# A change to a kernel

A Trainium2 kernel in raw Bass. Each change is traced through the code before it is run; then its result is given, and at the end why.

## The inputs

From the reference program:

~~~python
kernel_name = 'mk_gnn_resnorm_d4_gnn_r8_8fa63c'
~~~

The reference program's inputs, by name, type and shape:

~~~text
x: float32 [6250, 128]
src: int32 [106250]
dst: int32 [106250]
edge_attr_128: float32 [106250, 128]
edge_attr_16: float32 [106250, 16]
edge_attr_64: float32 [106250, 64]
L0_gnn_eps: float32 [4]
L0_gnn_W1: float32 [4, 128, 128]
L0_gnn_b1: float32 [4, 128]
L0_gnn_bn1_g: float32 [4, 128]
L0_gnn_bn1_b: float32 [4, 128]
L0_gnn_W2: float32 [4, 128, 128]
L0_gnn_b2: float32 [4, 128]
L0_gnn_bn2_g: float32 [4, 128]
L0_gnn_bn2_b: float32 [4, 128]
L0_gnn_obn_g: float32 [4, 128]
L0_gnn_obn_b: float32 [4, 128]
L0_gnn_ln_g: float32 [128]
L0_gnn_ln_b: float32 [128]
L0_gnn_fp_W1: float32 [128, 256]
L0_gnn_fp_b1: float32 [256]
L0_gnn_fp_ln1_g: float32 [256]
L0_gnn_fp_ln1_b: float32 [256]
L0_gnn_fp_W2: float32 [256, 128]
L0_gnn_fp_b2: float32 [128]
L0_gnn_fp_ln2_g: float32 [128]
L0_gnn_fp_ln2_b: float32 [128]
L1_gnn_W_S_w: float32 [128, 128]
L1_gnn_W_S_b: float32 [128]
L1_gnn_W_T_w: float32 [128, 128]
L1_gnn_W_T_b: float32 [128]
L1_gnn_T_w: float32 [128, 64]
L1_gnn_T_b: float32 [128]
L2_gnn_We: float32 [16, 128]
L2_gnn_be: float32 [128]
L2_gnn_W1: float32 [4, 128, 128]
L2_gnn_b1: float32 [4, 128]
L2_gnn_W2: float32 [4, 128, 128]
L2_gnn_b2: float32 [4, 128]
L2_gnn_gamma: float32 [4, 128]
L2_gnn_beta: float32 [4, 128]
L3_gnn_WQ: float32 [128, 128]
L3_gnn_WK: float32 [128, 128]
L3_gnn_WV: float32 [128, 128]
L3_gnn_WE: float32 [128, 128]
L3_gnn_bn_gamma: float32 [128]
L3_gnn_bn_beta: float32 [128]
~~~

## The kernel

This version passes the check below. Parts that the changes do not touch are left out, as marked.

~~~python
from contextlib import ExitStack
import numpy as np
import concourse.bass as bass
from concourse import mybir
F32, I32, U8, U16 = mybir.dt.float32, mybir.dt.int32, mybir.dt.uint8, mybir.dt.uint16
BF16 = mybir.dt.bfloat16
ALU, ACT = mybir.AluOpType, mybir.ActivationFunctionType
PE_E, DVE_E, SP_E = mybir.EngineType.PE, mybir.EngineType.DVE, mybir.EngineType.SP
ds = bass.ds
N, E, D = 6250, 106250, 128
P = 128
LAYERS = 4
# ... lines 13 to 20 left out
RING = 4
# ... lines 22 to 24 left out
NT = 125
# ... lines 26 to 28 left out
UNIT = 4
GSLOTS = P * UNIT
GROUPS = ((E + (UNIT - 1) * NTILES * NTILES) // UNIT + NTILES * (P - 1)) // P + 1
# ... lines 32 to 34 left out
GROUPS = TRIPS * Q
# ... lines 36 to 136 left out
        self.eng, self.sem, self.n, self.base, self.k = eng, sem, 0, None, 0
# ... lines 138 to 145 left out
    def link(self, ins):
        self.mark(ins)
        self.wait()
    def trip(self, i, per):
        self.base, self.k = self.n + i * per, 0
    def leave(self, trips, per):
        assert self.k == per, (self.k, per)
        self.n, self.base = self.n + trips * per, None
def program(nc, A):
    ctx = ExitStack()
    with ctx:
# ... lines 157 to 189 left out
        iota = sb("iota", [P, P])
# ... lines 191 to 200 left out
        ps = ctx.enter_context(nc.psum_tensor("ps", [P, 8, 512], F32))
# ... lines 202 to 229 left out
        tiles_of_e = part_of_big([P, 2, COLS])
        tile_f = {w: tiles_of_e[:, k, :] for k, w in enumerate("ds")}
        oh_e = part_of_big([P, RING * PER * BKT]).bitcast(BF16)\
            .rearrange("p (r t k b) -> p r t k b", r=RING, t=2, k=PER)
        prod = part_of_big([P, PER, 2, BKT])
        look = part_of_big([P, PER, 2])
        rank_e = part_of_big([P, PER])
        unit_i = part_of_big([P, PER]).bitcast(I32)
        same = part_of_big([P, PER, PER * P])
        earlier = part_of_big([P, PER * P])
        lower = earlier[:, (PER - 1) * P:]
        before = part_of_big([P, P])
        ones = part_of_big([P, P])
        tab = part_of_big([BKT, 2, 2 * BKT])
        turned_e = part_of_big([BKT, 2, PER * P])
        tile_b = part_of_big([BKT, RING, PER * P // 4]).bitcast(U8)
        key_b = part_of_big([P, RING, PER * P // 2]).bitcast(U16)
        a16_w = part_of_big([A16_4, PER, D])
        assert at[0] <= NA * NODES_PAD
        blank = part_of_big([P, UNIT, REC], RE * NODES_PAD)
        attr_t = part_of_big([P, RING, PER * P])
        a16_t = gath[0:A16_4, 0:RING, 0:P]
        key_i = {w: part_of_big([P, COLS]).bitcast(I32) for w in "ds"}
        key_f = part_of_big([P, COLS])
        assert at[0] <= 5 * NODES_PAD
        rec_r = part_of_big([P, RING, PER, REC], XT * NODES_PAD)
        bucket = part_of_big([P, COLS])
        assert at[0] <= HT * NODES_PAD
        small = gath[:, 4:8, :].rearrange("p a b -> p (a b)")
        sm_at = [0]
        def of_small(shape):
            n = int(np.prod(shape[1:]))
            v = small[0:shape[0], sm_at[0]:sm_at[0] + n]
            sm_at[0] += n
            assert sm_at[0] <= 4 * MSG_W
            return v if len(shape) == 2 else v.rearrange("p (a b) -> p a b", a=shape[1])
        hist_u, hist_in, pre = (of_small([BKT, 2, BKT]) for _ in range(3))
        base_u = of_small([BKT, 2, BKT])
        quad, some, blank_f = (of_small([BKT, BKT]) for _ in range(3))
        groups_of = of_small([BKT, 2])
        start_of = of_small([BKT, 2])
        groups_b = of_small([BKT, 2, P])
        starts_row = of_small([P, 2, BKT])
        le = of_small([P, BKT])
        col_part = of_small([P, GCOLS])
        tiles_f = of_small([P, 2, GCOLS])
        last_f = of_small([1, BKT])
        trash_at = of_small([P, 1])
        blank_at = sb("blank_at", [BKT, BKT], I32)
        tiles_i = sb("tiles_i", [P, 5, GCOLS], I32)
        oh_h = onehot[:, :, :].rearrange("p a b -> p (a b)")[:, 0:2 * 2 * HB * BKT]\
            .rearrange("p (r t k b) -> p r t k b", r=2, t=2, k=HB)
        keys_t = gath[:, 0, 0:P].bitcast(U16).rearrange("p (b e) -> p b e", b=2)
        dst_tiles_t = gath[:, 0, P:P + P // 2].bitcast(U8).rearrange("p (b e) -> p b e", b=2)
        src_v = gath[:, 1:3, :].rearrange("p a b -> p (a b)")[:, 0:COLS].bitcast(I32)
        meta_in = part_of_big([P, GROUPS, UNIT, 4], HT * NODES_PAD).bitcast(I32)
        pair = part_of_big([P, GROUPS, 2], AC * NODES_PAD).bitcast(I32)
        group_at = part_of_big([P, GROUPS]).bitcast(I32)
        pair_to = part_of_big([P, GROUPS]).bitcast(I32)
        pair_blank = row_b[:, 0:2, :].rearrange("p a b -> p (a b)")[:, 0:GROUPS * 8].bitcast(I32)\
            .rearrange("p (g w) -> p g w", w=2)
        att_re = part_of_big([P, Q // 2, UNIT * REC], RE * NODES_PAD)
        att_gath = gath[:, :, :].rearrange("p r f -> p (r f)")[:, 0:(Q // 2 - 1) * UNIT * REC]\
            .rearrange("p (r w) -> p r w", w=UNIT * REC)
        assert UNIT * REC <= R_AT["v_b2"]
        def att_slot(q):
            if q < Q // 2:
                return att_re[:, q, :]
            return att_gath[:, q - Q // 2, :] if q < Q - 1 else rows[:, 0:UNIT * REC]
        ea_r = part_of_big([P, Q, MSG_W], HT * NODES_PAD)
        assert at[0] <= NA * NODES_PAD
        upper = big[:, :].bitcast(BF16).rearrange("p (n t) -> p n t", t=2)[:, :, 1]
        REST, LOW = HT * NODES_PAD - EARLY, AC * NODES_PAD - EARLY
        hots_t = onehot[:, :, :].bitcast(BF16)[:, :, 0:GSLOTS]
        kv_r = part_of_big([P, RING, PER, 2 * D], NA * NODES_PAD)
        eh_r = part_of_big([P, RING, PER, D])
        node_f = weights[:, 0:GROUPS * UNIT]
        oht_r = weights[:, GROUPS * UNIT:GROUPS * UNIT + 2 * GSLOTS].rearrange("p (r k e) -> p r k e", r=2, k=PER)
        assert GROUPS * UNIT + 2 * GSLOTS <= W_AT["ws"]
        vs_r = gath[:, :, :].rearrange("p r f -> p (r f)")[:, 0:RING * PER * SUMS_W]\
# ... lines 310 to 315 stand in the diff
        keys_in, vals_in, loaded = sem("keys_in"), sem("vals_in"), sem("loaded")
        consts, pool_step = sem("consts"), sem("pool_step")
        dve_chain, score_chain = sem("dve_chain"), sem("score_chain")
        blank_made, zeroed, tail_blank = sem("blank_made"), sem("zeroed"), sem("tail_blank")
        keys_made, keys_turned, keys_kept, keys_out = sem("keys_made"), sem("keys_turned"), sem("keys_kept"), sems("keys_out", 2)
        hist_hot, hist_read = sem("hist_hot"), sem("hist_read")
        table_step, table_sums = sem("table_step"), sem("table_sums")
        rows_made, rows_moved = sem("rows_made"), sem("rows_moved")
        last_blank, unit_blank = sem("last_blank"), sem("unit_blank")
        pair_hot, turned, ranked = (sem(k) for k in ("pair_hot", "turned", "ranked"))
        run_ready, tab_kept, look_ready, looked = (sem(k) for k in ("run_ready", "tab_kept", "look_ready", "looked"))
        placed, rec_mm, rec_ready = sem("placed"), sem("rec_mm"), sem("rec_ready")
        att_in, att2_in, key_in, rec_out = sems("att_in"), sems("att2_in"), sems("key_in"), sems("rec_out")
        tile_in = sems("tile_in")
        meta_loaded = sems("meta_loaded", PIECES)
        pair_made, pair_out, rows_out, src_in = sem("pair_made"), sem("pair_out"), sem("rows_out"), sem("src_in")
        pair_in, words_made = sem("pair_in"), sem("words_made")
        stored, gathered, ea_in = (sems(k, Q) for k in ("stored", "gathered", "ea_in"))
        row_in = sems("row_in", 2 * Q // RING)
        row_hot, rows_mm, evicted = sem("row_hot"), sem("rows_mm"), sem("evicted")
        row_spread = sem("row_spread")
        rest_made, low_cut = sem("rest_made"), sem("low_cut")
        onehot_ready, seg_done, seg_added = sem("onehot_ready"), sem("seg_done"), sem("seg_added")
        msg_sum, msg_ready = sem("msg_sum"), sem("msg_ready")
        distances = sem("distances")
        attn_ready, score_ready, exp_done = sem("attn_ready"), sem("score_ready"), sem("exp_done")
        q_hot, q_rows = sem("q_hot"), sem("q_rows")
        divided = sem("divided")
        kv_in, eh_in = sems("kv_in"), sems("eh_in")
        attn_hot, attn_sums = sem("attn_hot"), sem("attn_sums")
        q_row_in = sems("q_row_in", Q)
        hidden_full, hidden_free = sem("hidden_full"), sem("hidden_free")
        added = sem("added")
        ln_fifth = sem("ln_fifth")
        mm_full, mm_free = sem("mm_full"), sem("mm_free")
        act_blk = sem("act_blk")
        var_ready, std_ready = sem("var_ready"), sem("std_ready")
        stat_ready = sem("stat_ready")
        ln_part = sem("ln_part")
        io_done = sem("io_done")
        fifth_stored = sem("fifth_stored")
        block = ctx.enter_context(nc.Block())
        def without_upper(dve, src, dst, k):
            src, dst = (slice(b + k * FIFTH_W, b + (k + 1) * FIFTH_W) for b in (src, dst))
            return dve.tensor_tensor(big[0:NT, dst], big[0:NT, src], upper[0:NT, src], ALU.subtract)
        cuts = [0]
        def cut(dve, src, k):
            without_upper(dve, src * NODES_PAD, REST, k).then_inc(rest_made, 1)
            cuts[0] += 1
            dve.wait_ge(rest_made, cuts[0])
            without_upper(dve, REST, LOW, k).then_inc(low_cut, 1)
        def walk(eng, **mine):
            seen = {}
            stage = [0]
            def do(kind, *args):
                names = [kind, (kind, args[0])] if kind == "edges" else [kind]
                if kind in ("linear", "to_nat", "to_t", "linear_nat", "norm_linear", "norm_out", "conv", "attend") \
                        or (kind == "layer_norm" and args[5] is not None):
                    names.append("blocks")
                if kind == "layer_norm" and args[2] is not None:
                    names.append("scaled")
                if kind in ("norm_linear", "norm_out", "norm_apply"):
                    names.append("applied")
                if kind == "load_x" or kind == "linear_nat" and args[4]:
                    names.append("io")
                if kind == "layer_norm" and args[6]:
                    names.append("io_fifths")
                if kind in ("layer_norm", "attend", "norm_linear", "norm_apply") \
                        or (kind == "linear" and args[4] is not None):
                    names.append("norms")
                n = {x: seen.get(x, 0) for x in names}
                if kind in mine:
                    if stage[0]:
                        eng.wait_ge(stage_done, stage[0])
                    mine[kind](n, *args)
                stage[0] += 1
                for x in names:
                    seen[x] = seen.get(x, 0) + 1
            network(do)
            return stage[0]
# ... lines 396 to 412 left out
        def _(sp):
            def setup(n):
# ... lines 415 to 423 left out
                sp.dma_start(rec_units[SURE * P:UNITS + P, :].rearrange("(g p) w -> p g w", p=P),
                             blank.rearrange("p j w -> p (j w)").unsqueeze(1)
                             .to_broadcast([P, GROUPS + 1 - SURE, UNIT * REC])).then_inc(tail_blank, 16)
# ... lines 427 to 430 left out
            def prepare():
# ... lines 432 to 439 left out
                sp.dma_start(tile_at[:, :, :], tile_row.rearrange("a k p -> a (k p)")[:, 0:GROUPS].unsqueeze(0))\
# ... lines 441 to 485 left out
            def edges(n, way, l):
# ... lines 487 to 490 left out
                def lap(i, first, last):
                    for h in range(2):
                        for q in range(Q):
                            g = i * (2 * Q) + h * Q + q
                            sp.wait_ge(evicted, base + g + 1)
# ... lines 496 to 538 left out
        def _(pool):
            def setup(n):
                pool.iota(iota[:, :], [[1, P]], base=0, channel_multiplier=0,
                          allow_small_or_imprecise_dtypes=True).then_inc(consts, 1)
                pool.iota(part[:, :], [[0, 1]], base=0, channel_multiplier=1,
# ... lines 544 to 575 left out
            def metadata(n):
                pool.iota(pair[:, :, 1], [[P, GROUPS]], base=0, channel_multiplier=1).then_inc(pool_step, 1)
                pool.iota(group_at, [[P, GROUPS]], base=0, channel_multiplier=0).then_inc(pool_step, 1)
# ... lines 579 to 612 left out
        def _(pe):
# ... lines 614 to 670 left out
            def edges(n, way, l):
                _, nat_row, _, _ = own[way]
                base, laps_before = n["edges"] * GROUPS, n["edges"] * TRIPS
                def rows_of(i, first, last):
                    at_ = tiles_of(PE_E, nat_row, i * Q, Q)
                    for q in range(Q):
                        g, r = i * Q + q, q % RING
                        pe.wait_ge(row_hot, base + g + 1)
                        if not (first and q < RING):
                            pe.wait_ge(evicted, base + g - RING + 1)
# ... lines 681 to 688 left out
                def sums(i, first, last):
                    for q in range(Q):
# ... lines 691 to 698 left out
                        for j in range(UNIT):
                            if way == "attr":
                                x = att_slot(q)[:, j * REC + AT_EA:j * REC + AT_EA + D + AX]
                                ins = pe.matmul(ps[0:NT, RING + r, 0:D + AX], hots[:, r, j, :], x,
                                                start=j == 0, stop=j == UNIT - 1)
                            else:
                                ins = pe.matmul(ps[:, RING + r, 0:NT], unit_ring[:, q, j, :], hots[:, r, j, :],
# ... lines 706 to 708 left out
            def attn(n):
# ... lines 710 to 715 left out
                def sums(g, q):
                    pe.wait_ge(attn_hot, g + 1)
                    pe.wait_ge(attn_ready, g + 1)
                    for k in range(PER):
                        last = pe.matmul(ps[0:NT, q, 0:SUMS_W], hots[:, q, k, :], vs_r[:, q, k, :],
# ... lines 721 to 834 left out
        def _(act):
# ... lines 836 to 887 left out
            def edges(n, way, l):
# ... lines 889 to 894 left out
                def keep_rows(i, first, last):
                    for h in range(2):
                        for q in range(Q):
# ... lines 898 to 900 left out
                            act.activation(unit_ring[:, q, :, :], ps[:, q % RING, :].rearrange("p (k f) -> p k f", f=D),
                                           ACT.Copy).then_inc(evicted, 1)
# ... lines 903 to 918 left out
            def attn(n):
                def one_hots(g, q, wait):
                    if wait:
                        act.wait_ge(attn_sums, g - RING + 1)
                    for k in range(PER):
                        last = act.activation(hots[:, q, k, :], iota[:, 0:NT], ACT.Abs, scale=-1.0,
# ... lines 925 to 927 left out
                    act.activation(hots[:, q, :, :], hots[:, q, :, :], ACT.Relu, bias=one[:, 0:1], scale=-1.0)\
# ... lines 929 to 1058 left out
        def _(dve):
            ch, sch = Chain(dve, dve_chain), Chain(dve, score_chain)
            def setup(n):
# ... lines 1062 to 1073 left out
                dve.tensor_copy(blank[:, :, AT_META + 3].bitcast(I32), trash_at.to_broadcast([P, UNIT])).then_inc(blank_made, 1)
                dve.nop(nofuse=True).then_inc(stage_done, 1)
            def buckets(n):
# ... lines 1077 to 1086 left out
                def trip(i, first):
                    for r in range(2):
                        if not first:
                            dve.wait_ge(hist_read, 2 * i + r - 1)
                        for k, w in enumerate("ds"):
                            last = dve.tensor_tensor(
                                oh_h[:, r, k, :, :], iota[:, 0:BKT].unsqueeze(1).to_broadcast([P, HB, BKT]),
                                tile_f[w][:, ds((2 * i + r) * HB, HB)].unsqueeze(2).to_broadcast([P, HB, BKT]), ALU.is_equal)
# ... lines 1095 to 1127 left out
                ch.mark(dve.tensor_scalar(tiles_i[:, 4, :], tiles_f[:, 0, :], -1.0, float(SUMS_W), ALU.add, ALU.mult))
                ch.link(dve.tensor_tensor(last_f[:, :], starts_row[0:1, 0, :], ps[0:1, 4, 128:128 + BKT], ALU.add))
                ch.link(dve.tensor_scalar(last_f[:, :], last_f[:, :], -1.0, 0.0, ALU.add, ALU.max))
                dve.tensor_scalar(last_at[:, :], last_f[:, :], float(P), None, ALU.mult).then_inc(rows_made, 1)
                tr = trash_at[0:BKT, 0:1]
                ch.mark(dve.tensor_scalar(some[:, :], hist_u[:, 0, :], 1.0, None, ALU.min))
                ch.link(dve.scalar_tensor_tensor(blank_f[:, :], hist_u[:, 0, :], -1.0, base_u[:, 0, :], ALU.add, ALU.add))
                ch.link(dve.tensor_scalar(blank_f[:, :], blank_f[:, :], tr, None, ALU.subtract))
                ch.link(dve.tensor_tensor(blank_f[:, :], blank_f[:, :], some[:, :], ALU.mult))
                ch.mark(dve.tensor_scalar(blank_at[:, :], blank_f[:, :], tr, None, ALU.add))
                dve.wait_ge(table_sums, 3)
                for k in range(2):
                    last = dve.tensor_tensor(tab[:, k, BKT:2 * BKT], ps[0:BKT, 6, 0:BKT], base_u[:, 0, :], ALU.subtract)
                ch.link(last)
                dve.wait_ge(vals_in, 16)
                dve.tensor_copy(meta_e[:, :, 0], src_v).then_inc(stage_done, 1)
            def scatter(n):
                dve.wait_ge(loaded, 16 * (5 + PER))
                ch.link(dve.tensor_scalar(eps1[:, :], rows[:, R_AT["eps"]:R_AT["eps"] + LAYERS], 1.0, None, ALU.add))
                def hot(g, q, fresh):
                    if not fresh:
                        dve.wait_ge(run_ready, g - RING + 2)
                    dve.tensor_tensor(oh_e[:, q, :, :, :],
                                      iota[:, 0:BKT].unsqueeze(1).unsqueeze(1).to_broadcast([P, 2, PER, BKT]),
                                      tiles_of_e[:, :, ds(g * PER, PER)].unsqueeze(3).to_broadcast([P, 2, PER, BKT]),
                                      ALU.is_equal).then_inc(pair_hot, 1)
                def turn(g, q, trip, fresh):
                    dve.wait_ge(tile_in[q], 16 * (trip + 1))
                    if not fresh:
                        dve.wait_ge(look_ready, g - 1)
                    dve.tensor_scalar(turned_e[:, q % 2, :], tile_b[:, q, :], part[0:BKT, 0:1], None, ALU.is_equal)\
                       .then_inc(turned, 1)
                def lap(i, first, last_lap):
                    ch.trip(i, 4 * RING)
                    for q in range(RING):
                        g = i * RING + q
                        if first and q == 0:
                            hot(0, 0, True)
                            hot(1, 1, True)
                            turn(0, 0, 0, True)
                        if not (last_lap and q >= RING - 2):
                            hot(g + 2, (q + 2) % RING, first and q < 2)
                        if not (last_lap and q == RING - 1):
                            turn(g + 1, (q + 1) % RING, i + (q + 1) // RING, first and q == 0)
                        dve.wait_ge(key_in[q], 16 * (i + 1))
                        for k in range(PER):
                            last = dve.scalar_tensor_tensor(same[:, k, 0:(k + 1) * P], key_b[:, q, 0:(k + 1) * P],
                                                            bucket[:, ds(g * PER + k, 1)], earlier[:, (PER - 1 - k) * P:],
                                                            ALU.is_equal, ALU.mult, accum_out=rank_e[:, k:k + 1])
                        last.then_inc(ranked, 1)
                        dve.wait_ge(look_ready, g + 1)
                        dve.tensor_tensor(prod, ps[:, 3 * (q % 2), 0:PER * 2 * BKT].rearrange("p (k t b) -> p k t b", k=PER, t=2),
                                          oh_e[:, q, 1, :, :].unsqueeze(2).to_broadcast([P, PER, 2, BKT]), ALU.mult)\
                           .then_inc(looked, 1)
                        dve.wait_ge(looked, g + 1)
                        ch.link(dve.tensor_reduce(look.rearrange("p k t -> p (k t)"), prod.rearrange("p k t b -> p (k t) b"),
                                                  mybir.AxisListType.X, ALU.add))
                        dve.wait_ge(ranked, g + 1)
                        if not first:
                            dve.wait_ge(rec_out[q], 16 * PER * i)
                        ch.link(dve.tensor_tensor(idx_ring[:, q, :], look[:, :, 0], rank_e[:, :], ALU.add))
                        ch.link(dve.tensor_single_scalar(unit_i[:, :], idx_ring[:, q, :], 2, ALU.arith_shift_right))
                        ch.mark(dve.tensor_tensor(rec_r[:, q, :, AT_META + 3].bitcast(I32), unit_i[:, :], look[:, :, 1], ALU.add))
                        ch.wait()
                        dve.nop(nofuse=True).then_inc(placed, 1)
                laps(dve, LOADS, lap)
                ch.leave(LOADS, 4 * RING)
            def metadata(n):
                pair_b = pair.rearrange("p g w -> p (g w)").bitcast(U8).rearrange("p (g w) -> p g w", w=8)
                for k in range(PIECES):
                    g = slice(k * PGROUPS, (k + 1) * PGROUPS)
                    s = slice(k * PGROUPS * UNIT, (k + 1) * PGROUPS * UNIT)
                    dve.wait_ge(meta_loaded[k], 16 * UNIT)
                    ch.link(dve.tensor_copy(unit_at["d"][:, g], meta_in[:, g, 0, 3]))
                    if k == 0:
                        dve.wait_ge(pool_step, 5)
                    ch.link(dve.scalar_tensor_tensor(pair_to[:, g], unit_at["d"][:, g], float(UNITS), group_at[:, g],
                                                     ALU.is_ge, ALU.mult))
                    ch.mark(dve.tensor_tensor(pair_to[:, g], pair_to[:, g], unit_at["d"][:, g], ALU.add))
                    dve.tensor_copy(pair_b[:, g, 0:UNIT], meta_in[:, g, :, 1])
# ... lines 1208 to 1213 stand in the diff
            def edges(n, way, l):
                _, _, w, sum_row = own[way]
                base, laps_before = n["edges"] * GROUPS, n["edges"] * TRIPS
                SETS = 2 * Q // RING
                def row_here(i, k):
                    dve.wait_ge(row_in[k], 16 * (n["edges"] * (TRIPS // 2) + i + 1))
                def spread(k):
                    words = row_b[:, k, :].bitcast(I32)
                    dve.stream_shuffle(words, words, [0] * 32).then_inc(row_spread, 1)
                def row_hots(i, first, last):
                    for h in range(2):
                        for q in range(Q):
                            k = (h * Q + q) // RING
                            if q % RING == 0:
                                dve.wait_ge(row_spread, n["edges"] * (GROUPS // RING) + i * SETS + k + 1)
                            g, r = i * (2 * Q) + h * Q + q, q % RING
                            if not (first and h == 0 and q < RING):
                                dve.wait_ge(rows_mm, base + g - RING + 1)
                            more = q % RING == 1 and not (last and k == SETS - 1)
                            if more:
                                row_here(i + (k + 1) // SETS, (k + 1) % SETS)
                            dve.tensor_scalar(hots_t[0:NT, r, :].rearrange("p (j u) -> p j u", u=P),
                                              row_b[0:NT, k, q % RING * GSLOTS:(q % RING + 1) * GSLOTS]
                                              .rearrange("p (u j) -> p j u", j=UNIT), part[0:NT, 0:1], None,
                                              ALU.is_equal).then_inc(row_hot, 1)
                            if more:
                                spread((k + 1) % SETS)
                if n["edges"] == 0:
                    for b in (REST, LOW):
                        dve.memset(big[0:NT, b + NTILES * D:b + BKT * D], 0.0)
                    for k in range(FIFTHS):
                        cut(dve, NA, k)
                row_here(0, 0)
                spread(0)
                laps(dve, TRIPS // 2, row_hots)
                dve.wait_ge(rows_mm, base + GROUPS)
                if way == "sum":
                    dve.tensor_scalar(T(AC), T(XT), eps1[:, l:l + 1], None, ALU.mult)
                elif way == "msg":
                    dve.tensor_copy(T(AC), T(XT))
                else:
                    dve.memset(T(AC), 0.0)
                    dve.memset(T(HT, NODES_PAD), 0.0)
                ch.link(dve.memset(T(AC, NODES_PAD)[:, N:], 0.0))
# ... lines 1258 to 1264 stand in the diff
                    dve.wait_ge(gathered[q], 16 * (laps_before + i + 1))
                    dve.wait_ge(ea_in[q], 16 * (n["edges", way] * TRIPS + i + 1))
                    dve.tensor_tensor(gath[:, q, :], gath[:, q, :], ea_r[:, q, :], ALU.add).then_inc(msg_sum, 1)
                def add(g, r, at_, first):
                    dve.wait_ge(seg_done, base + g + 1)
                    if not first:
                        dve.wait_ge(seg_added, base + g)
                    if way == "attr":
                        a, z = (big[0:NT, ds(at_ + b * NODES_PAD, w_)] for b, w_ in ((AC, D), (HT, AX)))
                        dve.tensor_tensor(a, a, ps[0:NT, RING + r, 0:D], ALU.add)
                        ins = dve.tensor_tensor(z, z, ps[0:NT, RING + r, D:D + AX], ALU.add)
                    else:
                        a = big[:, ds(at_ + AC * NODES_PAD, NT)]
                        ins = dve.tensor_tensor(a, a, ps[:, RING + r, 0:NT], ALU.add)
                    ins.then_inc(seg_added, 1)
                if w == "s":
                    dve.wait_ge(src_in, 16 * 3)
                one_hots(0, 0, True)
                one_hots(1, 1, True)
                if way == "msg":
                    dve.tensor_tensor(nat(NA), nat(NA), row(("v_b2", l)).unsqueeze(1).to_broadcast([NT, NTILES, D]),
                                      ALU.add)
                    message(0, 0)
                    message(0, 1)
                def lap(i, first, last):
                    at_ = tiles_of(DVE_E, sum_row, i * Q, Q)
                    for q in range(Q):
                        g = i * Q + q
                        if not (last and q >= Q - 2):
                            one_hots(g + 2, (q + 2) % RING, first and q < 2)
                        if way == "msg" and not (last and q >= Q - 2):
                            message(i + (q + 2) // Q, (q + 2) % Q)
                        add(g, q % RING, at_[q], first and q == 0)
                laps(dve, TRIPS, lap)
                dve.wait_ge(seg_added, base + GROUPS)
                dve.nop(nofuse=True).then_inc(stage_done, 1)
            def attn_prep(n):
                dve.memset(big[0:NT, RE * NODES_PAD + NTILES * D:(RE + 1) * NODES_PAD], 0.0)
                dve.tensor_copy(node_f, node["d"][:, :]).then_inc(stage_done, 1)
            def attn(n):
                lag = 3
                ch.link(dve.memset(big[:, HT * NODES_PAD:HT * NODES_PAD + BKT * SUMS_W], 0.0))
                def q_one_hots(i, q):
                    dve.wait_ge(q_row_in[q], 16 * (i + 1))
                    dve.tensor_scalar(oht_r[0:NT, q % 2, :, :],
                                      row_b[0:NT, q // RING, q % RING * GSLOTS:(q % RING + 1) * GSLOTS]
                                      .rearrange("p (u j) -> p j u", j=UNIT), part[0:NT, 0:1], None,
                                      ALU.is_equal).then_inc(q_hot, 1)
                def quads(q):
                    return gath[:, 6 + q % 2, :].rearrange("p (k f) -> p k f", f=D)
                def add(g, q, at_):
                    dve.wait_ge(attn_sums, g + 1)
                    ch.wait()
                    a = big[0:NT, ds(at_ + HT * NODES_PAD, SUMS_W)]
                    ch.mark(dve.tensor_tensor(a, a, ps[0:NT, q, 0:SUMS_W], ALU.add))
                def times_q(g, trip, q):
                    dve.wait_ge(kv_in[q], 16 * PER * trip)
                    dve.wait_ge(q_rows, g + 1)
                    sch.mark(dve.tensor_tensor(quads(q), kv_r[:, q, :, 0:D],
                                               ps[:, 6 + q % 2, :].rearrange("p (k f) -> p k f", f=D), ALU.mult))
                def times_eh(trip, q):
                    dve.wait_ge(eh_in[q], 16 * trip)
                    sch.wait()
                    sch.mark(dve.tensor_tensor(quads(q), quads(q), eh_r[:, q, :, :], ALU.mult))
                def head_sums(q):
                    sch.wait()
                    sch.mark(dve.tensor_reduce(heads[:, q, :], gath[:, 6 + q % 2, :].rearrange("p (h d) -> p h d", d=DH),
                                               mybir.AxisListType.X, ALU.add))
                def clamp(q):
                    sch.wait()
                    dve.tensor_scalar(heads[:, q, :], heads[:, q, :], -5.0 * DH ** 0.5, 5.0 * DH ** 0.5,
                                      ALU.max, ALU.min).then_inc(score_ready, 1)
                def times_scores(g, q):
                    dve.wait_ge(exp_done, g + 1)
                    dve.tensor_tensor(vs_r[:, q, :, 0:D].rearrange("p k (h d) -> p k h d", d=DH),
                                      kv_r[:, q, :, D:2 * D].rearrange("p k (h d) -> p k h d", d=DH),
                                      vs_r[:, q, :, D:SUMS_W].unsqueeze(3).to_broadcast([P, PER, HEADS, DH]),
                                      ALU.mult).then_inc(attn_ready, 1)
                def lap(i, first, last):
                    ch.trip(i, Q)
                    sch.trip(i, 3 * Q)
                    if not first:
                        ch.k -= lag
                        at_ = tiles_of(DVE_E, ATT_D, i * Q - lag, Q)
                    else:
                        at_ = (0,) * lag + tuple(tiles_of(DVE_E, ATT_D, 0, Q - lag))
                    for q in range(Q):
                        g, r, trip = i * Q + q, q % RING, i * (Q // RING) + q // RING + 1
                        times_q(g, trip, r)
                        if not (last and q >= Q - 2):
                            q_one_hots(i + (q + 2) // Q, (q + 2) % Q)
                        times_eh(trip, r)
                        head_sums(r)
                        clamp(r)
                        if not (first and q == 0):
                            times_scores(g - 1, (q - 1) % RING)
                        if not (first and q < lag):
                            add(g - lag, (q - lag) % RING, at_[q])
# ... lines 1363 to 1445 left out
            def linear_nat(n, terms, w, bias, dst, tab):
                base = n["blocks"] * NBLK
                with dve.Fori(0, SWEEPS) as i:
                    for s in range(SLOTS_PS):
# ... lines 1450 to 1454 left out
                        else:
                            ins = dve.tensor_tensor(d.rearrange("p (t w) -> p t w", w=w),
                                                    p_.rearrange("p (t w) -> p t w", w=w),
                                                    row(bias, w).unsqueeze(1).to_broadcast([NT, 2, w]), ALU.add)
# ... lines 1459 to 1462 left out
            def layer_norm(n, b, w, g, h, relu, to, tab, have, then_cut=False):
# ... lines 1464 to 1485 left out
                for i in range(5):
# ... lines 1487 to 1492 left out
                    ch.link(dve.tensor_tensor(x, x, row(g, w).unsqueeze(1).to_broadcast([NT, k, w]), ALU.mult))
                    last = dve.tensor_tensor(x, x, row(h, w).unsqueeze(1).to_broadcast([NT, k, w]), ALU.add)
# ... lines 1495 to 1509 left out
            def attend(n):
# ... lines 1511 to 1514 left out
                for i in range(5):
                    v = sums_at[:, i * k:(i + 1) * k, 0:D].rearrange("p t (h d) -> p t h d", d=DH)
                    dve.tensor_tensor(v, v, z[:, i * k:(i + 1) * k, :].unsqueeze(3).to_broadcast([NT, k, HEADS, DH]),
# ... lines 1518 to 1584 left out
~~~

## The check

Each version is built for the chip and then run in the instruction-level simulator with its race detector on. The run must end, and the outputs must be finite and agree with the reference within bounds. A version can fail by a data race, a semaphore race, a deadlock, NaN or inf, wrong values, a read of memory that it has not written, or a refusal by the build. The simulator fills memory that was never written with NaN and refuses most reads of bytes that still belong to an earlier tile. The race detector takes semaphore waits and drains, with what follows from them, as order. Queue order serves between TensorE's matmuls and transposes, except in the row-tile case below; on another engine it does not order a compute instruction's write after an earlier compute instruction's read, whatever the distance. It also counts as data races, when nothing orders them, two engines on one PSUM bank and 32-partition quadrant, reads included; two matmuls from different row tiles of one tiling mode into one bank and quadrant; and two Pool instructions in which different Q7 cores both read or both write the same 16 partitions, the cores being counted from each operand's start partition. A wait on an engine's compute instruction covers its earlier compute instructions. Most reads of SBUF or PSUM bytes last written under another tensor's name are refused, padding included.

## Change 1, to the kernel above

~~~diff
--- before.py
+++ after.py
@@ -310,6 +310,7 @@
             .rearrange("p (r k f) -> p r k f", r=RING, k=PER)
         assert RING * PER * SUMS_W <= 6 * MSG_W
         sums_at = big[0:NT, HT * NODES_PAD:HT * NODES_PAD + NTILES * SUMS_W].rearrange("p (t f) -> p t f", f=SUMS_W)
+        iota_ps = ps[:, RING + 1, 2 * P:2 * P + NT]
         hots = onehot[:, :, 0:UNIT * NT].rearrange("p r (k e) -> p r k e", e=NT)
         ea_kept = sem("ea_kept")
         stage_done = sem("stage_done")
@@ -1208,6 +1209,7 @@
                     dve.tensor_copy(node["d"][:, s].rearrange("p (g j) -> p g j", j=UNIT), meta_in[:, g, :, 2])
                     dve.tensor_copy(src_at[:, s].rearrange("p (g j) -> p g j", j=UNIT), meta_in[:, g, :, 0])\
                        .then_inc(pair_made, 1)
+                ch.link(dve.tensor_copy(iota_ps, iota[:, 0:NT]))
                 dve.wait_ge(pair_in, 16)
                 dve.tensor_copy(group_at.bitcast(U8).rearrange("p (g w) -> p g w", w=UNIT), pair_b[:, :, 0:UNIT])\
                    .then_inc(words_made, 1)
@@ -1258,7 +1260,7 @@
                 def one_hots(g, r, fresh):
                     if not fresh:
                         dve.wait_ge(seg_done, base + g - RING + 1)
-                    dve.tensor_tensor(hots[:, r, :, :], iota[:, 0:NT].unsqueeze(1).to_broadcast([P, UNIT, NT]),
+                    dve.tensor_tensor(hots[:, r, :, :], iota_ps.unsqueeze(1).to_broadcast([P, UNIT, NT]),
                                       node[w][:, ds(g * UNIT, UNIT)].unsqueeze(2).to_broadcast([P, UNIT, NT]),
                                       ALU.is_equal).then_inc(onehot_ready, 1)
                 def message(i, q):
~~~

### Trace

1. Hunks, in order.
 - Hunk 1 names `iota_ps = ps[:, RING + 1, 2 * P:2 * P + NT]`: bank 5, fp32 columns 256 to 380, all 128 partitions.
 - Hunk 2 adds in `metadata` a DVE copy of `iota[:, 0:NT]` into it, through `ch.link`.
 - Hunk 3 makes `one_hots` in `edges` read `iota_ps` instead of the SBUF `iota`. No semaphore is added elsewhere.

2. Legality. The copy writes fp32 into PSUM, a 4-byte dtype, 125 columns, ending at column 380 of 512, so it stays in one bank. In `one_hots` the PSUM operand is the only PSUM tensor input; `node[w]` is the SBUF `node`, and the output `hots` lies in SBUF. The Trainium skill's PSUM page allows VectorE at most one tensor input from PSUM, so the new operand is legal. Shape [P, UNIT, NT] = [128, 4, 125] is unchanged.

3. First write before first read. The copy stands after the `PIECES` loop in `metadata`, and `ch.link` marks and waits on its completion. Its source `iota` was made by Pool in `setup` under `consts`; `buckets` has already read it on DVE. If `edges` follows `metadata`, as its use of `node` implies, no NaN is read from unwritten columns.

4. Chain count. `ch.link` in `metadata` is outside any `ch.trip`, so no `leave` assertion counts it. The chain number grows by one, and later waits take their values from the same object. No semaphore race follows from this.

5. Who else uses bank 5 inside `edges`? PE in `sums` writes `ps[0:NT, RING + r, 0:D + AX]` for `attr`, else `ps[:, RING + r, 0:NT]`. If r is q % RING, as in DVE's matching `add(g, q % RING, ...)`, r = 1 gives bank 5. Groups 1, 5, 9 and so on land there. Columns 0 to 124, or 0 to D + AX - 1, are apart from 256 to 380, so within `edges` the bytes do not overlap for the non-attr ways. The conflict rule, however, goes by bank and quadrant: the skill's PSUM page says a different address in the same bank and quadrant still collides.

6. Is the DVE read ordered against that PE write? First trip, by hand, base = 0:
 - `one_hots(0, 0, True)` and `one_hots(1, 1, True)` run with no wait on `seg_done`; `onehot_ready` reaches 2.
 - Lap, q = 0, g = 0: `one_hots(2, 2, True)` is fresh and again waits for nothing. It reads bank 5.
 - PE's group 1 needs hots slot 1, which is ready at `onehot_ready` 2, thus before `one_hots(2)`. Its four matmuls write bank 5.
 - Nothing printed makes `one_hots(2)` wait for `seg_done` 2, nor gives group 1 a reason to need `onehot_ready` 3.

7. Could an earlier wait on DVE close this? Before `one_hots(2)` there is no `add`, since `add(0, ...)` comes after it. In `msg` only `message(0,0)` and `message(0,1)` come between, and they wait on DMA, not on PE.

8. Middle trip, g = 4. Before `one_hots(6, 2, False)`, `seg_done >= 6 - 4 + 1 = 3` is waited, and the preceding `add(3, ...)` waited `seg_done >= 4`. Groups 0 to 3 are finished. Group 4 in bank 4 and group 5 in bank 5 are free to run, since hots 5 was made in the previous lap step. The read for group 6 therefore stands beside the PE write of group 5 in bank 5, unordered. `one_hots(7)`, issued at g = 5, follows only `add(4)` with `seg_done >= 5`, so group 5 (done at 6) may still be writing. Near the end, one_hots for the last groups has the same lag of two whenever an r = 1 group is in flight.

9. Do the left-out PE lines 691 to 698 change this? They hold the waits of `sums`. An order that closed the pair would have to make group 1 wait for `onehot_ready` 3, or a later DVE increment. In the unchanged kernel a group needs only its own hots and a free bank. Those lines are not shown, so this stays the one reservation.

10. DVE's own traffic: `add` with r = 1 reads bank 5 on DVE, the same engine as the `iota_ps` read, so no two-engine conflict arises there. ACT's `keep_rows` reads `q % RING`, banks 0 to 3.

11. Persistence of the bytes. Between `metadata` and later `edges` calls, the `linear` and normalisation stages use `ps`; their banks and widths are left out. If one covers bank 5 beyond column 256, the iota row is lost and the hots turn wrong. A possible second fault, met later than the race of step 6 or beside it.

12. Weighing. The shared bank is certain, with PE writes and DVE reads two groups apart and no wait between them in the first trip already. Possible wrong values from overwritten columns rank below it. The forecast is a data race of PSUM bank kind in bank 5, between `one_hots(g + 2)` and the matmuls of an r = 1 group.

Verdict before the run: it fails with a data race (chance of passing: 3 in 100).

### Result

The version failed with a data race.

~~~text
PsumBankConflict: PSUM bank conflict (core 0): PE WRITE(ps) and the earlier DVE READ(ps) both use PSUM bank 5, partitions 0-31, and nothing orders them: the earlier instruction is DVE instruction #2969 and engine PE is only synchronized with DVE instructions through #2966.
Prior Instruction I-42126 : DVE TensorTensor out=[dt.float32@onehot_set+1536:[[2048, 128], [1, 500]]] in=[dt.float32@ps_set+2816:[[4096, 128], [0, 4], [1, 125]], dt.uint8@node_d_set+12:[[1088, 128], [1, 4], [0, 125]]] op=AluOpType.is_equal  update:S[onehot_ready]++1
Current Instruction I-19327 :  PE Matmult wait:S[gathered1]>=16 out=[dt.float32@ps_set+2560:[[4096, 128], [1, 125]]] in=[dt.float32@onehot_set+512:[[2048, 128], [1, 125]], dt.float32@gath_set+512:[[4096, 128], [1, 128]]] start_tensor_calc=True stop_tensor_calc=False tile_size=(128, 128) tile_position=(0, 0) 
~~~

## Trying a fix

Step 6 found this: DVE #2969 is the `one_hots(2, 2, True)` read of `iota_ps` in bank 5, while PE, synchronized only through #2966, writes group 1 there. A repair must read a bank no group in flight uses; the group's own bank qualifies.

~~~diff
--- before.py
+++ after.py
@@ -311,5 +311,5 @@
         assert RING * PER * SUMS_W <= 6 * MSG_W
         sums_at = big[0:NT, HT * NODES_PAD:HT * NODES_PAD + NTILES * SUMS_W].rearrange("p (t f) -> p t f", f=SUMS_W)
-        iota_ps = ps[:, RING + 1, 2 * P:2 * P + NT]
+        iota_ps = [ps[:, RING + r, 2 * P:2 * P + NT] for r in range(RING)]
         hots = onehot[:, :, 0:UNIT * NT].rearrange("p r (k e) -> p r k e", e=NT)
         ea_kept = sem("ea_kept")
@@ -1210,5 +1210,4 @@
                     dve.tensor_copy(src_at[:, s].rearrange("p (g j) -> p g j", j=UNIT), meta_in[:, g, :, 0])\
                        .then_inc(pair_made, 1)
-                ch.link(dve.tensor_copy(iota_ps, iota[:, 0:NT]))
                 dve.wait_ge(pair_in, 16)
                 dve.tensor_copy(group_at.bitcast(U8).rearrange("p (g w) -> p g w", w=UNIT), pair_b[:, :, 0:UNIT])\
@@ -1261,5 +1260,5 @@
                     if not fresh:
                         dve.wait_ge(seg_done, base + g - RING + 1)
-                    dve.tensor_tensor(hots[:, r, :, :], iota_ps.unsqueeze(1).to_broadcast([P, UNIT, NT]),
+                    dve.tensor_tensor(hots[:, r, :, :], iota_ps[r].unsqueeze(1).to_broadcast([P, UNIT, NT]),
                                       node[w][:, ds(g * UNIT, UNIT)].unsqueeze(2).to_broadcast([P, UNIT, NT]),
                                       ALU.is_equal).then_inc(onehot_ready, 1)
@@ -1282,4 +1281,7 @@
                 if w == "s":
                     dve.wait_ge(src_in, 16 * 3)
+                for r in range(RING):
+                    filled = dve.tensor_copy(iota_ps[r], iota[:, 0:NT])
+                ch.link(filled)
                 one_hots(0, 0, True)
                 one_hots(1, 1, True)
~~~

`one_hots(g, r)` now reads bank RING + r: group g - 4 is waited for through `seg_done`, and group g likely waits for this `onehot_ready`. The four copies follow `rows_mm` and a chain wait, so earlier PE, ACT and DVE uses should be ordered, and refilling in each `edges` call also removes the overwrite risk of step 11. What remains is PE or ACT work in left-out lines that touches banks 4 to 7; that risk looks small. Chance of passing: 88 in 100.

The patched version passed the check.

The pass confirms the patch and does not show whether the row would have outlived other stages; nothing was run on a chip. The cause's "DVE #2969 is the `one_hots(2, 2, True)` read" is false: `onehot_set+1536` is slot 3 and `node_d_set+12` is group 12/4 = 3, so it is `one_hots(3, 3, True)`. The patch cures the fault, adds no wait inside the laps, and gives up only the single copy in `metadata`. "A repair must read a bank no group in flight uses" is too strict: a wait that orders each read against the group in flight, or the SBUF `iota` itself, would also do. That group g comes after its own one-hots was called likely; the unchanged kernel passes the check, so it must hold, since the same matmuls read those hots. That the four copies meet no unordered use of banks 4 to 7 from other stages rests on left-out lines and on the passing run.

## Why change 1 failed

The rule that decides the case is the check's: PE and DVE on one PSUM bank and quadrant need an order, whatever the columns, and the skill's PSUM page agrees. `one_hots(3)` is fresh, so it skips its `seg_done` wait, which even if taken would ask for only 3 - 4 + 1 = 0. The `add(0, ...)` before it waited only for `seg_done` 1, which is group 0, and group 1 does not need hots 3. Before the change the same loop read `iota` from SBUF, where no PSUM bank is shared.

A chip would be harmed too if the two overlap in time: the page measured `PSUM_COLLISION`, status 1004, and mostly wrong data for the reader.

The trace in hindsight. The forecast was right. Steps 5 and 6 decided it. Step 6 followed `one_hots(2)`; the message names `one_hots(3)`, against the same group 1.

Step 7, "only `message(0,0)` and `message(0,1)` come between", is false: the `nat(NA)` bias add stands there too, without a wait.

Step 9 rested on left-out PE lines; the message settles that they do not order the reported pair. Its "only its own hots and a free bank" is too narrow: the reported matmul also carries a wait on a gather, which does not order it after `one_hots(3)`. Step 11's second fault, lost columns between stages, was not put to a run; the patched version avoids it, as it rewrites the row in all four banks in each `edges` call.

To carry over. When a constant read by DVE is moved into PSUM, list every access by another engine to the same bank and quadrants, whatever its columns and reads included, and check that each DVE read, in the fresh start and in the steady loop alike, is ordered before or after it.
